# Prefill of the expert slot table: a 16-row constant tile in an overlaid SBUF region, filled by VectorE and sent in two DMAs

A Trainium2 kernel in raw Bass, reviewed for correctness before it was run.

## The reference

~~~python
import numpy as np
import jax
import jax.numpy as jnp
def _softmax(x, axis=-1):
    return jax.nn.softmax(x, axis=axis)
def _gelu(x):
    return jax.nn.gelu(x, approximate=True)
def _silu(x):
    return jax.nn.silu(x)
def _sigmoid(x):
    return jax.nn.sigmoid(x)
def _layernorm(x, axis=-1, eps=1e-05):
    m = jnp.mean(x, axis=axis, keepdims=True)
    v = jnp.var(x, axis=axis, keepdims=True)
    return (x - m) / jnp.sqrt(v + eps)
def _scatter_add(tgt, idx, src, axis=0):
    return tgt.at[idx].add(src)
def _segment_sum(src, seg, n):
    return jax.ops.segment_sum(src, seg, n)
kernel_name = 'mk_macaron_d1_jaxref_r8_33ad34'
def setup_inputs(seed: int=0):
    np.random.seed(seed)
    _w = jnp.asarray
    def _L0_attn_setup():
        import jax, jax.numpy as jnp
        import numpy as np
        D_MODEL = 256
        NUM_HEADS = 16
        HEAD_DIM = D_MODEL // NUM_HEADS
        SCALE = HEAD_DIM ** (-0.5)
        ALPHA = 1.0
        key = jax.random.key(seed)
        ks = jax.random.split(key, 9)
        B, T = (2, 256)
        s = 0.02
        w = lambda k: jax.random.normal(k, (D_MODEL, D_MODEL), jnp.float32) * s
        b = lambda k: jax.random.normal(k, (D_MODEL,), jnp.float32) * s
        return {'x': jax.random.normal(ks[0], (B, T, D_MODEL), jnp.float32), 'q_w': w(ks[1]), 'q_b': b(ks[2]), 'k_w': w(ks[3]), 'k_b': b(ks[4]), 'v_w': w(ks[5]), 'v_b': b(ks[6]), 'o_w': w(ks[7]), 'o_b': b(ks[8])}
    _L0_attn_in = _L0_attn_setup()
    def _L0_ffn_setup():
        import jax, jax.numpy as jnp
        import numpy as np
        TOPK = 2
        NORM_TOPK = True
        SCALE = 1.0
        EPS = 1e-09
        key = jax.random.key(seed)
        ks = jax.random.split(key, 9)
        h, i, E = (256, 128, 16)
        std = 0.02
        return {'x': jax.random.normal(ks[0], (1, 256, h), jnp.float32), 'Wr': jax.random.normal(ks[1], (E, h), jnp.float32) * std, 'bias': jnp.zeros((E,), jnp.float32), 'Wg': jax.random.normal(ks[2], (E, h, i), jnp.float32) * std, 'Wu': jax.random.normal(ks[3], (E, h, i), jnp.float32) * std, 'Wd': jax.random.normal(ks[4], (E, i, h), jnp.float32) * std, 'sWg': jax.random.normal(ks[5], (h, i), jnp.float32) * std, 'sWu': jax.random.normal(ks[6], (h, i), jnp.float32) * std, 'sWd': jax.random.normal(ks[7], (i, h), jnp.float32) * std}
    _L0_ffn_in = _L0_ffn_setup()
    _d = {'L0_attn_x': _L0_attn_in['x'], 'L0_attn_q_w': _L0_attn_in['q_w'], 'L0_attn_q_b': _L0_attn_in['q_b'], 'L0_attn_k_w': _L0_attn_in['k_w'], 'L0_attn_k_b': _L0_attn_in['k_b'], 'L0_attn_v_w': _L0_attn_in['v_w'], 'L0_attn_v_b': _L0_attn_in['v_b'], 'L0_attn_o_w': _L0_attn_in['o_w'], 'L0_attn_o_b': _L0_attn_in['o_b'], 'L0_ffn_Wr': _L0_ffn_in['Wr'], 'L0_ffn_bias': _L0_ffn_in['bias'], 'L0_ffn_Wg': _L0_ffn_in['Wg'], 'L0_ffn_Wu': _L0_ffn_in['Wu'], 'L0_ffn_Wd': _L0_ffn_in['Wd'], 'L0_ffn_sWg': _L0_ffn_in['sWg'], 'L0_ffn_sWu': _L0_ffn_in['sWu'], 'L0_ffn_sWd': _L0_ffn_in['sWd']}
    _x0 = _d['L0_attn_x']
    _d['L0_attn_x'] = jax.random.normal(jax.random.fold_in(jax.random.key(seed), 1), (2, 512, 256), dtype=_x0.dtype)
    del _x0
    return _d
def reference(L0_attn_x, L0_attn_q_w, L0_attn_q_b, L0_attn_k_w, L0_attn_k_b, L0_attn_v_w, L0_attn_v_b, L0_attn_o_w, L0_attn_o_b, L0_ffn_Wr, L0_ffn_bias, L0_ffn_Wg, L0_ffn_Wu, L0_ffn_Wd, L0_ffn_sWg, L0_ffn_sWu, L0_ffn_sWd):
    def _L0_attn_ref(x, q_w, q_b, k_w, k_b, v_w, v_b, o_w, o_b):
        import jax, jax.numpy as jnp
        import numpy as np
        D_MODEL = 256
        NUM_HEADS = 16
        HEAD_DIM = D_MODEL // NUM_HEADS
        SCALE = HEAD_DIM ** (-0.5)
        ALPHA = 1.0
        B, T, D = x.shape
        H, HD = (NUM_HEADS, HEAD_DIM)
        def proj_split(w, bias):
            y = x @ w.T + bias
            return y.reshape(B, T, H, HD).transpose(0, 2, 1, 3).reshape(B * H, T, HD)
        Q = proj_split(q_w, q_b)
        K = proj_split(k_w, k_b)
        V = proj_split(v_w, v_b)
        S = jnp.einsum('hid,hjd->hij', K, Q) * SCALE
        idx = jnp.arange(T)
        delta = idx[:, None] - idx[None, :]
        decay = jnp.where(delta < 0, 0.0, -delta.astype(jnp.float32) ** ALPHA)
        S = jnp.where(delta < 0, -jnp.inf, S) + decay
        C = jax.nn.softmax(S, axis=-1)
        attn = jnp.einsum('hij,hjd->hid', C, V)
        attn = attn.reshape(B, H, T, HD).transpose(0, 2, 1, 3).reshape(B, T, D)
        return attn @ o_w.T + o_b
    def _L0_ffn_ref(x, Wr, bias, Wg, Wu, Wd, sWg, sWu, sWd):
        import jax, jax.numpy as jnp
        import numpy as np
        TOPK = 2
        NORM_TOPK = True
        SCALE = 1.0
        EPS = 1e-09
        b, s, h = x.shape
        E = Wr.shape[0]
        xt = x.reshape(b * s, h)
        logits = xt @ Wr.T + bias
        probs = jax.nn.softmax(logits, axis=-1)
        topk_val, topk_idx = jax.lax.top_k(probs, TOPK)
        if NORM_TOPK:
            w = topk_val / (jnp.sum(topk_val, axis=-1, keepdims=True) + EPS)
        else:
            w = topk_val
        w = w * SCALE
        g = jnp.einsum('th,ehi->tei', xt, Wg)
        u = jnp.einsum('th,ehi->tei', xt, Wu)
        y = jnp.einsum('tei,eih->teh', jax.nn.silu(g) * u, Wd)
        oh = jax.nn.one_hot(topk_idx, E, dtype=x.dtype)
        routed = jnp.einsum('tke,tk,teh->th', oh, w, y)
        shared = jax.nn.silu(xt @ sWg) * (xt @ sWu) @ sWd
        return (routed + shared).reshape(b, s, h)
    x = L0_attn_x
    x = x + 0.5 * _L0_ffn_ref(_layernorm(x, axis=-1), L0_ffn_Wr, L0_ffn_bias, L0_ffn_Wg, L0_ffn_Wu, L0_ffn_Wd, L0_ffn_sWg, L0_ffn_sWu, L0_ffn_sWd)
    x = x + _L0_attn_ref(_layernorm(x, axis=-1), L0_attn_q_w, L0_attn_q_b, L0_attn_k_w, L0_attn_k_b, L0_attn_v_w, L0_attn_v_b, L0_attn_o_w, L0_attn_o_b)
    x = x + 0.5 * _L0_ffn_ref(_layernorm(x, axis=-1), L0_ffn_Wr, L0_ffn_bias, L0_ffn_Wg, L0_ffn_Wu, L0_ffn_Wd, L0_ffn_sWg, L0_ffn_sWu, L0_ffn_sWd)
    return x
_drawn_inputs = setup_inputs
def setup_inputs(seed=0):
    import zlib
    import numpy as np
    out = dict(_drawn_inputs(seed))
    spreads = {'L0_ffn_bias': (0.0, 0.8)}
    factors = {'L0_attn_q_w': 8.0,
     'L0_attn_q_b': 64.0,
     'L0_attn_k_w': 8.0,
     'L0_attn_k_b': 22.548,
     'L0_attn_v_b': 8.0,
     'L0_attn_o_b': 2.954,
     'L0_ffn_Wr': 7.39,
     'L0_ffn_Wg': 6.784,
     'L0_ffn_Wu': 6.694,
     'L0_ffn_Wd': 6.69,
     'L0_ffn_sWg': 4.845,
     'L0_ffn_sWu': 4.753,
     'L0_ffn_sWd': 4.769}
    for name, (base, spread) in spreads.items():
        noise = np.random.default_rng([zlib.crc32(name.encode()), seed]).standard_normal(out[name].shape)
        drawn = base * np.exp(spread * noise) if base else spread * noise
        out[name] = jnp.asarray(drawn.astype(out[name].dtype))
    for name, factor in factors.items():
        out[name] = (out[name] * factor).astype(out[name].dtype)
    return out
~~~

## The kernel before

This version passed the check below.

Parts that the change does not touch are left out, as marked.

~~~python
from contextlib import ExitStack
import concourse.bass as bass
from concourse import mybir
ALU = mybir.AluOpType
ACT = mybir.ActivationFunctionType
AX = mybir.AxisListType
F32 = mybir.dt.float32
F32R = mybir.dt.float32r
BF16 = mybir.dt.bfloat16
I32 = mybir.dt.int32
U32 = mybir.dt.uint32
P = 128
NEG = -3.0e38
def macaron_kernel(nc, x, q_w, k_w, v_w, o_w, qk_b, v_b, o_b, r_w, r_b, experts, masks, out):
    B, SEQ, D = x.shape
    E = experts.shape[0] - 1
    F = experts.shape[2] // 6
    N = B * SEQ
    NT = N // P
    KT = D // P
    NP_ = NT // 2
    H, HD = 16, 16
    QT = SEQ // P
    NB = (2 * N + E * (P - 1)) // P
    G = 4
    NG = B * H // G
    RING = 4
    XRING = 8
    PEEL = 5
    EPS_LN, EPS_TOP = 1e-5, 1e-9
    WE = KT * 2 * F + D
    GU = 2 * F
    XW = D + 1
    NOWHERE = 1 << 29
    STK = 6 * HD
    STM = STK + 2
    STD = STM + 6
    VW = HD + 1
# ... lines 39 to 41 left out
    slots_x = nc.dram_tensor("slots_x", (NB * P, XW), F32, kind="Internal").ap()
    results = nc.dram_tensor("results", (2 * 2 * N, D), F32, kind="Internal").ap()
    parts_d = nc.dram_tensor("parts_d", (2, KT, B, 3, P, SEQ), BF16, kind="Internal").ap()
    with ExitStack() as ctx:
        def sb(name, shape, dt=F32, to=ctx):
            return to.enter_context(nc.sbuf_tensor(name, shape, dt))
        def sem(name):
            return ctx.enter_context(nc.semaphore(name))
        bank = [ctx.enter_context(nc.psum_tensor(f"bank{i}", [P, 512], F32)) for i in range(8)]
        wh = sb("wh", [P, E + 1, WE], F32R)
        r0 = ExitStack()
        w_raw = sb("w_raw", [P, E + 1, WE], F32, r0)
        r0.close()
        wl = sb("wl", [P, E + 1, WE], F32R)
        rw = [sb(f"rw_{i}", [P, KT, E], F32R) for i in "hl"]
        rw_s = sb("rw_s", [P, KT, E])
        res = sb("res", [P, NT, D])
        xn = sb("xn", [P, NT, XW])
        att = xn
        to_row = sb("to_row", [P, 4, NT], I32)
        ident = sb("ident", [P, P])
        ident_b = sb("ident_b", [P, P], BF16)
# ... lines 64 to 69 left out
        warm = sb("warm", [P, 8])
        eps = sb("eps", [P, 1])
        dec = sb("dec", [P, SEQ])
        hide = sb("hide", [P, P], BF16)
        rows_k = sb("rows_k", [6, SEQ], BF16)
        rows_q = sb("rows_q", [8, SEQ], BF16)
        qkb = sb("qkb", [P, 2, KT])
        vb = sb("vb", [P, D])
        ob = sb("ob", [P, D])
        rb = sb("rb", [P, E])
        dn = sb("dn", [P, E])
        kk = sb("kk", [P, NT])
        lt = sb("lt", [P, E, E], BF16)
        bno = sb("bno", [1, NB])
        mx = sb("mx", [P, NT])
        rsum = sb("rsum", [P, NT])
        top = sb("top", [P, 2, NT])
        fst = sb("fst", [P, NT])
        gate = sb("gate", [P, 2, NT])
        nblk = sb("nblk", [P, E])
        base = sb("base", [P, E])
        incl = sb("incl", [1, E])
        bex = sb("bex", [1, NB])
        bexi = sb("bexi", [1, NB + 1], I32)
        slot = sb("slot", [P, 2, NT], U32)
        r1 = ExitStack()
        xnT = [sb(f"xnT_{i}", [P, KT, N], F32R, r1) for i in "hl"]
        r1.close()
        r1 = ExitStack()
        sb("below_wa", [P, 2 * KT * N], F32, r1)
        r0 = ExitStack()
        wa_raw = [sb(f"wa_raw{j}", [P, KT, D], F32, r0) for j in "qkv"]
        r0.close()
        wa_l = [sb(f"wa{j}_l", [P, KT, D], F32R, r1) for j in "qkv"]
        wa = [[sb(f"wa{j}_h", [P, KT, D], F32R, r1), wa_l[j]] for j in range(3)]
        r1.close()
        ct = [sb(f"ct{i}", [P, 1280]) for i in range(6)]
        r2 = ExitStack()
        r0 = ExitStack()
        place_k = sb("place_k", [6, SEQ], F32, r0)
        place_q = sb("place_q", [8, SEQ], F32, r0)
        r0.close()
        yg = [sb(f"yg{i}", [P, 2, D], F32, r2) for i in range(4)]
        r0 = ExitStack()
        yg += [sb(f"yg{i}", [P, 2, D], F32, r0) for i in range(4, NT)]
        r0.close()
        xb = [sb(f"xb{i}", [P, XW], F32, r2) for i in range(4)]
        yi = [sb(f"yi{i}", [P, 1], U32, r2) for i in range(2 * RING)]
        xT = [[sb(f"xT{j}_{i}", [P, KT, P], F32R, r2) for i in "hl"] for j in range(2)]
        sg = [sb(f"sg{i}", [P, F], F32, r2) for i in range(2)]
        hm = [sb(f"hm{i}", [P, F], F32, r2) for i in range(2)]
        hT = [[sb(f"hT{j}_{i}", [P, P], F32R, r2) for i in "hl"] for j in range(2)]
        ysb = [sb(f"ysb{i}", [P, D], F32, r2) for i in range(RING)]
        zeros = sb("zeros", [P, XW], F32, r2)
        lgT = sb("lgT", [E, N], F32, r2)
        lg = sb("lg", [P, NT, E], F32, r2)
        pr = sb("pr", [P, NT, E], F32, r2)
        tmp = sb("tmp", [P, NT, E], F32, r2)
        oh = sb("oh", [P, 2, NT, E], F32, r2)
        ohs = sb("ohs", [P, NT, E], BF16, r2)
        big = sb("big", [P, NB * E], F32, r2)
        iota_i = sb("iota_i", [P, 512], I32, r2)
        r2.close()
        r3 = ExitStack()
        sb("below_xo", [P, 4 * G * SEQ], BF16, r3)
        xo = [sb(f"xo_{i}", [P, KT, SEQ], F32R, r3) for i in "hl"]
        r3.close()
        stk_k, stk_q = [], []
        for i in range(3):
            stk_k.append(sb(f"stk_k{i}", [STD, G, SEQ], BF16))
            stk_q.append(sb(f"stk_q{i}", [STD, G, SEQ], BF16))
        r4 = ExitStack()
        negm = [sb(f"negm{i}", [P, 2, G * QT], BF16, r4) for i in range(2)]
        mmax = [sb(f"mmax{i}", [P, G * QT], F32, r4) for i in range(2)]
        mT = [sb(f"mT{i}", [2 * G * QT, P], BF16, r4) for i in range(2)]
        rc = sb("rc", [P, QT, G], F32, r4)
        r3 = ExitStack()
        pq = [sb(f"pq{i}", [P, 512], F32, r3) for i in range(2)]
        part = [sb(f"part{j}", [P, 3, SEQ], BF16, r3) for j in range(3)]
        for t in (0, NT // 2):
            part.append(xn[:, t:t + 4, :].rearrange("p t d -> p (t d)")[:, 0:3 * SEQ // 2].bitcast(BF16)
                        .rearrange("p (i t) -> p i t", i=3))
        r3.close()
        r3 = ExitStack()
        osb = [sb(f"osb{i}", [P, 512], F32, r3) for i in range(2)]
        wo_h = sb("wo_h", [P, KT, D], F32R, r3)
        r0 = ExitStack()
        wo_raw = sb("wo_raw", [P, KT, D], F32, r0)
        r0.close()
        wo = [wo_h, sb("wo_l", [P, KT, D], F32R, r3)]
        r3.close()
        r4.close()
        sb("below_v", [P, 3584], F32)
        r5 = ExitStack()
        V = sb("V", [P, NT, H * VW + 16], F32, r5)
        r5.close()
        xb += [sb(f"xb{i}", [P, XW]) for i in range(4, XRING)]
        s_x = [sem(f"s_x{r}") for r in range(NP_)]
        s_small = sem("s_small")
# ... lines 169 to 173 left out
        s_rw = sem("s_rw")
        s_zero = sem("s_zero")
        s_fill = sem("s_fill")
        s_dv = sem("s_dv")
        s_pool = sem("s_pool")
# ... lines 179 to 253 left out
        EARLY = 8
        NJ = NT + NB
        t_tiles = [(0,), (3, 1), (2,)]
        ct_at = {0: 0, 3: 512, 1: 640, 2: 1024}
        LEAD = 6
# ... lines 259 to 261 left out
        NH = B * H
        def three(eng, to, xs, ws, ins):
            terms = [(k, a, b) for k in range(KT) for a, b in ((0, 0), (0, 1), (1, 0))] if ins is None else ins
            for i, (k, a, b) in enumerate(terms):
                mm = eng.matmul(to, xs(k, a), ws(k, b), start=i == 0, stop=i == len(terms) - 1)
            return mm
        turns = [(n, r) for n in (0, 1) for r in range(NT // 2)]
        turns += [(2, 0), (2, 1), (3, 0), (3, 1), (2, 2), (2, 3), (3, 2), (3, 3)]
        def number(n, r):
            return turns.index((n, r)) + 1
        def turn_bank(n, r):
            return bank[r % 2 + (2 if n == 3 and r < 2 else 0)]
        def turned(n, r, i):
            to, at = (xo, 2 * P * r) if n == 2 and r < 2 else (xnT, 2 * P * r)
            return to[i][:, :, at:at + 2 * P]
        def landed(f, b):
            r = b % XRING
            return s_xb[r], 16 * (f * ((NB - r + XRING - 1) // XRING) + b // XRING + 1)
        def over_blocks(step):
            for b in range(NB + 3):
                step(b, [0 <= b - k < NB for k in range(4)])
        block = ctx.enter_context(nc.Block())
        @block.sync
        def _(sp):
            def load_x(r):
                sp.dma_start(res[:, 2 * r:2 * r + 2, :], x_v[:, 2 * r:2 * r + 2, :]).then_inc(s_x[r], 16)
            def load_expert(q):
                sp.dma_start(w_raw[:, order[q], :], experts[order[q]]).then_inc(s_w[q], 16)
            for r in range(NP_):
                load_x(r)
            sp.dma_start(rw_s[:], r_w).then_inc(s_rws, 16)
            sp.dma_start(rb[:], r_b.partition_broadcast(P)).then_inc(s_small, 16)
            sp.dma_start(qkb[:], qk_b).then_inc(s_small, 16)
            sp.dma_start(vb[:], v_b.partition_broadcast(P)).then_inc(s_small, 16)
            sp.dma_start(ob[:], o_b.partition_broadcast(P)).then_inc(s_small, 16)
            load_expert(0)
            sp.wait_ge(s_zero, 3)
            sp.dma_start(slots_x.rearrange("(p a) d -> p a d", p=P),
                         zeros[:, None, :].to_broadcast([P, NB, XW])).then_inc(s_fill, 16)
            at = SEQ + 1 + P
            sp.wait_ge(s_place, 2)
            for to in (place_k[0:3, :], place_q[5:8, :]):
                sp.dma_start(to[0:2, :], masks[0:2, at:at + SEQ]).then_inc(s_msk, 16)
                sp.dma_start(to[2:3, :], masks[6:7, at:at + SEQ]).then_inc(s_msk, 16)
            for q in range(1, EARLY + 3):
                load_expert(q)
            for q, (gate_sem, count) in zip(range(EARLY + 3, E + 1, 2), ((s_to, 2), (s_sc[0], 8 * NT), (s_to, 3))):
                sp.wait_ge(gate_sem, count)
                load_expert(q)
                load_expert(q + 1)
            def blocks(f):
                def load(b):
                    sp.dma_start(xb[b % XRING][:], slots_x[b * P:(b + 1) * P, :]).then_inc(s_xb[b % XRING], 16)
                for i in range(4):
                    sp.wait_ge(s_sc[i], 16 * NT // 2 * (f + 1))
                for b in range(XRING):
                    load(b)
                if f == 0:
                    for j, w in enumerate((q_w, k_w, v_w)):
                        sp.dma_start(wa_raw[j][:], w).then_inc(s_was[j], 16)
                    sp.dma_start(dec[:], masks[:, 0:SEQ]).then_inc(s_dcy, 16)
                for b in range(XRING, NB):
                    sp.wait_ge(s_xt, f * NB + b - XRING + 1)
                    sp.wait_ge(s_yi, f * NB + b - XRING + 1)
                    load(b)
            def load_results(f):
                for r in range(RING):
                    sp.wait_ge(s_ys[r], 16 * ((NB - r + RING - 1) // RING) * (f + 1))
                rows_v = results.rearrange("(f k t p) d -> f t p k d", f=2, k=2, p=P)
                for t in range(NT):
                    sp.dma_start(yg[t][:], rows_v[f, t]).then_inc(s_yg[t], 16)
            def attention():
                def store_parts(it):
                    sp.wait_ge(s_pl, it + 1)
                    c, m, op = it // 4, it // 2 % 2, it % 2
                    sp.dma_start(parts_d[op, m, c].rearrange("i p t -> p i t"), part[it % 5][:])\
                        .then_inc(s_pd[it], 16)
                def load_stacks(g):
# ... lines 340 to 346 left out
                    for op, stk in ((1, stk_k), (0, stk_q)):
                        row = 0
                        for a, n in ((0, 3), (1, 2), (2, 1)):
                            src = parts_d[op, hg // 2, c].rearrange("i (d h) t -> d i h t", d=HD)
                            src = src[:, :, hg % 2 * G:(hg % 2 + 1) * G, :].rearrange("d i h t -> d i (h t)")
                            src = src[:, a:a + 1, :].to_broadcast([HD, n, G * SEQ]) if op else src[:, 0:n, :]
                            dst = stk[g % 3][row:row + n * HD, :, :].rearrange("p h t -> p (h t)")
                            sp.dma_start(dst, src).then_inc(s_stk[g % 3], 16)
                            row += n * HD
                def decay_rows(i):
                    for to, own in ((stk_k[i][STM:STD, :, :], rows_k), (stk_q[i][STK:STD, :, :], rows_q)):
                        n = own.shape[0]
                        sp.dma_start(to, own[:, None, :].to_broadcast([n, G, SEQ])).then_inc(s_dec, 16)
                def store_maxima(g):
                    sp.wait_ge(s_mts, g + 1)
                    dst = stk_k[g % 3][STK:STM, :, :].rearrange("a u (i t) -> a (u i) t", t=P)
                    sp.dma_start(dst, mT[g % 2][:]).then_inc(s_mr[g % 2], 16)
                for it in (0, 1):
                    store_parts(it)
                load_stacks(0)
                for it in (2, 3, 4):
                    store_parts(it)
                load_stacks(1)
                sp.wait_ge(s_row, 2)
                for i in range(3):
                    decay_rows(i)
                for it in (5, 6, 7):
                    store_parts(it)
                store_maxima(0)
                load_stacks(2)
                store_maxima(1)
                for g in range(3, NG):
                    load_stacks(g)
                    store_maxima(g - 1)
                store_maxima(NG - 1)
            blocks(0)
            load_results(0)
            attention()
            blocks(1)
            load_results(1)
            for t in range(NT):
                sp.wait_ge(s_cmb, NT + t + 1)
                sp.dma_start(out_v[:, t, :], res[:, t, :]).then_inc(s_out, 16)
            sp.wait_ge(s_out, 16 * NT)
        @block.gpsimd
        def _(pool):
            steps = [0]
            def link(ins):
                steps[0] += 1
                ins.then_inc(s_pool, 1)
                pool.wait_ge(s_pool, steps[0])
            pool.memset(eps[:], EPS_LN).then_inc(s_zero, 1)
            pool.memset(zeros[:, 0:D], 0.0).then_inc(s_zero, 1)
            pool.memset(zeros[:, D:XW].bitcast(I32), NOWHERE).then_inc(s_zero, 1)
            link(pool.memset(place_k[:], -1.0))
            link(pool.memset(place_q[:], 1.0))
            pool.affine_select(out=place_k[:], in_=place_k[:], compare_op=ALU.not_equal, fill=-1.0 * P, base=-5,
                               pattern=[[0, SEQ]], channel_multiplier=1).then_inc(s_place, 1)
            pool.affine_select(out=place_q[:], in_=place_q[:], compare_op=ALU.not_equal, fill=1.0 * P, base=-4,
                               pattern=[[0, SEQ]], channel_multiplier=1).then_inc(s_place, 1)
            link(pool.memset(ident[:], 0.0))
            pool.affine_select(out=ident[:], in_=ident[:], compare_op=ALU.not_equal, fill=1.0, base=0,
                               pattern=[[-1, P]], channel_multiplier=1).then_inc(s_const, 1)
            link(pool.iota(iota_i[:, 0:E], pattern=[[-1, E]], base=E, channel_multiplier=0))
            link(pool.tensor_copy(dn[:], iota_i[:, 0:E]))
            link(pool.iota(iota_i[:, 0:NT], pattern=[[P, NT]], base=0, channel_multiplier=0))
            link(pool.tensor_copy(kk[:], iota_i[:, 0:NT]))
            link(pool.iota(iota_i[0:1, 0:NB], pattern=[[P, NB]], base=0, channel_multiplier=0))
            link(pool.tensor_copy(bno[:], iota_i[0:1, 0:NB]))
            link(pool.memset(lt[:], float(P)))
            link(pool.affine_select(out=lt[:], in_=lt[:], compare_op=ALU.is_gt, fill=0.0, base=0,
                                    pattern=[[1, E], [-1, E]], channel_multiplier=0))
            link(pool.memset(ones_b[:], 1.0))
            link(pool.affine_select(out=below_b[:], in_=ones_b[:], compare_op=ALU.is_gt, fill=0.0, base=0,
                                    pattern=[[1, P]], channel_multiplier=-1))
            pool.tensor_copy(ident_b[:], ident[:]).then_inc(s_const, 1)
            link(pool.iota(to_row[:], pattern=[[P, 4 * NT]], base=0, channel_multiplier=1))
            link(pool.memset(hide[:], 0.0))
            pool.affine_select(out=hide[:], in_=hide[:], compare_op=ALU.is_ge, fill=NEG, base=0,
                               pattern=[[1, P]], channel_multiplier=-1).then_inc(s_hide, 1)
            def scatter(f):
                for k in range(2):
                    for half in range(2):
                        tiles = range(half * NT // 2, (half + 1) * NT // 2)
                        if k:
                            pool.wait_ge(s_sc[half], 16 * len(tiles) * (f + 1))
                        elif half == 0:
                            pool.wait_ge(s_xn, NP_ * (2 * f + 1))
                        pool.tensor_copy(xn[:, tiles[0]:tiles[-1] + 1, D].bitcast(I32),
                                         to_row[:, 2 * f + k, tiles[0]:tiles[-1] + 1]).then_inc(s_to, 1)
                        pool.wait_ge(s_to, 4 * f + 2 * k + half + 1)
                        pool.wait_ge(s_slot, 2 * f + k + 1)
                        if f == 0 and k == 0 and half == 0:
                            pool.wait_ge(s_fill, 16)
                        for t in tiles:
                            where = bass.IndirectOffsetOnAxis(ap=slot[:, k, t:t + 1], axis=0)
                            pool.indirect_dma_start(slots_x, where, xn[:, t, :], None)\
                                .then_inc(s_sc[2 * k + half], 16)
            def scatter_results(f):
                def step(b, live):
                    if live[0]:
                        pool.wait_ge(*landed(f, b))
                        pool.tensor_copy(yi[b % (2 * RING)][:], xb[b % XRING][:, D:XW].bitcast(U32)).then_inc(s_yi, 1)
                    if live[3]:
                        c = b - 3
                        pool.wait_ge(s_ye, f * NB + c + 1)
                        pool.wait_ge(s_yi, f * NB + c + 1)
                        where = bass.IndirectOffsetOnAxis(ap=yi[c % (2 * RING)][:], axis=0)
                        pool.indirect_dma_start(results, where, ysb[c % RING][:], None, bounds_check=4 * N - 1,
                                                oob_is_err=False).then_inc(s_ys[c % RING], 16)
                over_blocks(step)
            pool.wait_ge(s_small, 64)
            pool.tensor_scalar(qkb[:, 0, :], qkb[:, 0, :], HD ** -0.5, None, ALU.mult).then_inc(s_qkb, 1)
            scatter(0)
            scatter_results(0)
            pool.wait_ge(s_xt, NB)
            pool.memset(V[:], 1.0).then_inc(s_vone, 1)
            for it in range(8):
                pool.wait_ge(s_pm, it + 1)
                pool.tensor_tensor(part[it % 5][:, 2, :], pq[it % 2][:], part[it % 5][:, 1, :], ALU.subtract)\
                    .then_inc(s_pl, 1)
            for t in range(NT):
                pool.tensor_tensor(res[:, t, :], res[:, t, :], ob[:], ALU.add).then_inc(s_resb, 1)
            for it in range(3, 8):
                pool.wait_ge(s_pd[it], 16)
            raw = wo_raw[:]
            pool.dma_start(raw, o_w).then_inc(s_wos, 16)
            pool.wait_ge(s_wos, 16)
            link(pool.tensor_copy(wo[0][:], raw))
            pool.tensor_tensor(wo[1][:], raw, wo[0][:].bitcast(F32), ALU.subtract).then_inc(s_wo, 1)
# ... lines 477 to 479 left out
        def _(act):
# ... lines 481 to 509 left out
                load_table(ACT.Exp)
                act.wait_ge(s_lg, f + 1)
                act.activation(pr[:], lg[:], ACT.Exp).then_inc(s_ex, 1)
                load_table(ACT.Silu)
                if f == 0:
                    for q in range(1, EARLY):
                        split_high(q)
                for i in range(NT + 2):
                    if i < NT:
                        hidden(f * NJ + i, (f * NJ + i) % 2, i < 2 and not f)
                    if 0 <= i - 1 < NT:
                        hidden_high(f * NJ + i - 1, (f * NJ + i - 1) % 2, i - 1 < 2 and not f)
                    if f == 0 and EARLY + i <= E:
                        split_high(EARLY + i)
                if f == 0:
                    act.wait_ge(s_msk, 64)
                    act.activation(rows_k[:], place_k[:], ACT.Copy).then_inc(s_row, 1)
                    act.activation(rows_q[:], place_q[:], ACT.Copy).then_inc(s_row, 1)
                def step(b, live):
                    j = f * NJ + NT + b
                    if live[0]:
                        act.wait_ge(s_xt, f * NB + b + 1)
                        if b < 2:
                            act.wait_ge(s_gu, j - 1)
                        act.activation(xT[b % 2][0][:], bank[b % 2][:, 0:D].rearrange("p (k t) -> p k t", k=KT),
                                       ACT.Copy).then_inc(s_xth, 1)
                    if live[1]:
                        hidden(j - 1, (j - 1) % 2, False)
                    if live[2]:
                        hidden_high(j - 2, j % 2, False)
                over_blocks(step)
                if f == 0:
                    for j in range(3):
                        act.wait_ge(s_was[j], 16)
                        act.activation(wa[j][0][:], wa_raw[j][:], ACT.Copy, scale=1.0 if j else HD ** -0.5)\
                            .then_inc(s_wah, 1)
            act.wait_ge(s_zero, 2)
            load_table(ACT.Sqrt)
            for r in range(NP_ + 2):
                if r < NP_:
                    deviation(0, r)
                if r == 2:
                    act.wait_ge(s_rws, 16)
                    act.activation(rw[0][:], rw_s[:], ACT.Copy).then_inc(s_rw, 1)
                if r >= 2:
                    turn_high(0, r - 2)
            split_high(0)
            logits_out(0, 0)
            logits_out(0, 1)
            ffn(0)
            def part_high(it):
                m, op = it // 2 % 2, it % 2
                act.wait_ge(s_qk, it + 1)
                if it >= 5:
                    act.wait_ge(s_pd[it - 5], 16)
                act.activation(part[it % 5][:, 0, :], bank[2 + it % 2][:], ACT.Identity, bias=qkb[:, op, m:m + 1])\
                    .then_inc(s_ph, 1)
            load_table(ACT.Sqrt)
            act.wait_ge(s_qkb, 1)
            for r in range(3):
                deviation(1, r)
                if r < 2:
                    turn_high(1, r)
            def part_middle(it):
                act.wait_ge(s_pr, it + 1)
                act.activation(part[it % 5][:, 1, :], pq[it % 2][:], ACT.Copy).then_inc(s_pm, 1)
            part_high(0)
            part_high(1)
            part_middle(0)
            deviation(1, 3)
            turn_high(1, 2)
            part_high(2)
            part_middle(1)
# ... lines 583 to 624 left out
        def _(pe):
# ... lines 626 to 635 left out
            def gate_up(j, par, first, xs, ws):
                if not first:
                    pe.wait_ge(s_hm, j - 1)
                three(pe, bank[2 + par][:, 0:GU], xs, ws, None).then_inc(s_gu, 1)
            def hidden_turn(j, par, first):
                pe.wait_ge(s_hm, j + 1)
# ... lines 642 to 648 left out
            def logits(n, r):
                pe.wait_ge(s_tlo, number(n, r))
                mm = three(pe, bank[4 + r // 2][0:E, r % 2 * 2 * P:(r % 2 + 1) * 2 * P],
                           lambda k, a: rw[a][:, k, :],
                           lambda k, b: xnT[b][:, k, 2 * r * P:2 * (r + 1) * P], None)
                if r % 2:
                    mm.then_inc(s_rt, 1)
# ... lines 656 to 730 left out
            def v_products(tiles):
                for t in tiles:
                    if t >= QT:
                        pe.wait_ge(s_v, t - QT + 1)
                    three(pe, bank[v_bank[t]][:, 0:D], rows(t), lambda k, b: wa[2][b][:, k, :], None)\
                        .then_inc(s_vp, 1)
            def qk_product(it):
# ... lines 738 to 740 left out
                three(pe, bank[2 + it % 2][:], lambda k, a: wa[op][a][:, k, m * P:(m + 1) * P],
                      lambda k, b: xnT[b][:, k, c * SEQ:(c + 1) * SEQ], None).then_inc(s_qk, 1)
            def score(n, i):
                g, u, num = n // G, n % G, QT * n + QT - 1 - i
# ... lines 745 to 750 left out
            def scores_t(n, i):
# ... lines 752 to 762 left out
                n_d = len(tiles)
                pe.matmul(to[:, 0:n_d * P], ident_b[:], hide[:, None, :].to_broadcast([P, n_d, P]), start=False,
                          stop=True, skip_group_check=True).then_inc(s_st, 1)
            def maxima_turn(g):
# ... lines 767 to 817 left out
            def project(t):
                if t >= 2:
                    pe.wait_ge(s_res2, t - 1)
                own = (lambda k, a: xo[a][:, k, t * P:(t + 1) * P]) if t < QT else rows(t)
                three(pe, bank[o_bank[t // QT][t % 2]][:, 0:D], own, lambda k, b: wo[b][:, k, :], None)\
                    .then_inc(s_o, 1)
            for n in range(G - LEAD, NH + G):
# ... lines 825 to 876 left out
        def _(dve):
# ... lines 878 to 905 left out
            def over_e(a):
                return a.unsqueeze(2).to_broadcast([P, NT, E])
            def over_t(a):
                return a[:, None, :].to_broadcast([P, NT, E])
            def route(f):
                dve.wait_ge(s_lr, 2 * f + 2)
# ... lines 912 to 936 left out
                cnt = big[:, 0:E * NT].rearrange("p (e k) -> p e k", k=NT)
                link(tt(cnt, bank[4][:, 0:E].unsqueeze(2).to_broadcast([P, E, NT]),
                        kk[:, None, :].to_broadcast([P, E, NT]), ALU.is_gt))
                link(red(nblk[:], cnt, AX.X, ALU.add))
                before = big[:, 0:E * E].rearrange("p (e g) -> p e g", g=E)
                link(tt(before, nblk[:, None, :].to_broadcast([P, E, E]), lt[:], ALU.mult))
                link(red(base[:], before, AX.X, ALU.add))
                dve.wait_ge(s_rk, f + 1)
# ... lines 945 to 950 left out
                ends = big[0:1, 0:NB * (E - 1)].rearrange("p (b e) -> p b e", e=E - 1)
                link(tt(ends, incl[:, None, 0:E - 1].to_broadcast([1, NB, E - 1]),
                        bno[:].unsqueeze(2).to_broadcast([1, NB, E - 1]), ALU.is_le))
                with nc.allow_low_precision(reason="sums of whole numbers, exact in float32"):
                    link(red(bex[:], ends, AX.X, ALU.add))
                dve.tensor_scalar(bexi[:, 0:NB], bex[:], float(WE), None, ALU.mult).then_inc(s_bex, 1)
                link(tt(top[:], top[:], rsum[:, None, :].to_broadcast([P, 2, NT]), ALU.mult))
                link(tt(fst[:], top[:, 0, :], top[:, 1, :], ALU.add))
                link(dve.tensor_scalar(fst[:], fst[:], EPS_TOP, None, ALU.add))
                link(dve.reciprocal(rsum[:], fst[:]))
                link(dve.scalar_tensor_tensor(out=gate[:], in0=top[:], scalar=0.5,
                                              in1=rsum[:, None, :].to_broadcast([P, 2, NT]),
                                              op0=ALU.mult, op1=ALU.mult))
            def times_up(j, par, first):
# ... lines 965 to 990 left out
                        dve.wait_ge(s_xth, f * NB + b + 1)
                        dve.tensor_tensor(xT[b % 2][1][:], bank[b % 2][:, 0:D].rearrange("p (k t) -> p k t", k=KT),
                                          xT[b % 2][0][:].bitcast(F32), ALU.subtract).then_inc(s_xtl, 1)
                    if live[1]:
                        times_up(j - 1, (j - 1) % 2, b - 1 >= 2)
                    if live[2]:
                        hidden_low(j - 2, j % 2)
                    if live[3]:
                        r = (b - 3) % RING
                        dve.wait_ge(s_y, j - 2)
                        if f or b - 3 >= RING:
                            dve.wait_ge(s_ys[r], 16 * ((NB - r + RING - 1) // RING * f + (b - 3) // RING))
                        dve.tensor_copy(ysb[r][:], bank[6 + (j - 3) % 2][:, 0:D]).then_inc(s_ye, 1)
                over_blocks(step)
                dve.wait_ge(s_ysh, NT * (f + 1))
                if f == 0:
                    for j in range(3):
                        dve.wait_ge(s_wah, j + 1)
                        dve.scalar_tensor_tensor(out=wa[j][1][:], in0=wa_raw[j][:], scalar=1.0 if j else HD ** -0.5,
                                                 in1=wa[j][0][:].bitcast(F32), op0=ALU.mult, op1=ALU.subtract)\
                            .then_inc(s_wap, 1)
            def combine(f, r, ks=(0, 1)):
                for k in ks:
                    for t in (2 * r, 2 * r + 1):
                        if k == 0:
                            dve.wait_ge(s_yg[t], 16 * (f + 1))
                        else:
                            dve.wait_ge(s_cm0, NT * f + t + 1)
                        dve.scalar_tensor_tensor(out=res[:, t, :], in0=yg[t][:, k, :],
                                                 scalar=gate[:, k, t:t + 1], in1=res[:, t, :], op0=ALU.mult,
                                                 op1=ALU.add).then_inc((s_cm0, s_cmb)[k], 1)
            def loaded(r):
                dve.wait_ge(s_x[r], 16)
            def router_low():
                dve.wait_ge(s_rw, 1)
                dve.tensor_tensor(rw[1][:], rw_s[:], rw[0][:].bitcast(F32), ALU.subtract).then_inc(s_rw, 1)
            for r in range(NP_ + 2):
                if r < NP_:
                    loaded(r)
                    statistics(r)
                if 1 <= r <= NP_:
                    normal_rows(0, r - 1)
                if r == NP_:
                    router_low()
                if r >= 2:
                    turn_low(0, r - 2)
            split_low(0)
            ffn(0)
            def part_rest(it):
                m, op = it // 2 % 2, it % 2
                dve.wait_ge(s_ph, it + 1)
                if it >= 2:
                    dve.wait_ge(s_pl, it - 1)
                dve.scalar_tensor_tensor(out=pq[it % 2][:], in0=bank[2 + it % 2][:], scalar=qkb[:, op, m:m + 1],
                                         in1=part[it % 5][:, 0, :], op0=ALU.add, op1=ALU.subtract)\
                    .then_inc(s_pr, 1)
            def v_rows(tiles):
                for t in tiles:
                    dve.wait_ge(s_vp, t + 1)
                    to = V[:, t, 0:H * VW].rearrange("p (h w) -> p h w", w=VW)[:, :, 0:HD]
                    dve.tensor_tensor(to, bank[v_bank[t]][:, 0:D].rearrange("p (h w) -> p h w", w=HD),
                                      vb[:].rearrange("p (h w) -> p h w", w=HD), ALU.add).then_inc(s_v, 1)
            combine(0, 0)
            dve.wait_ge(s_cmb, 2)
            statistics(0)
            combine(0, 1)
            normal_rows(1, 0)
            dve.wait_ge(s_cmb, 4)
            statistics(1)
            combine(0, 2, (0,))
            normal_rows(1, 1)
            turn_low(1, 0)
            combine(0, 2, (1,))
# ... lines 1064 to 1088 left out
            def negated(g):
                if g >= 2:
                    dve.wait_ge(s_mt, g - 1)
                dve.wait_ge(s_max, QT * G * (g + 1))
                link(dve.tensor_scalar(negm[g % 2][:, 0, :], mmax[g % 2][:], -1.0, None, ALU.mult))
                dve.scalar_tensor_tensor(out=negm[g % 2][:, 1, :], in0=mmax[g % 2][:], scalar=-1.0,
                                         in1=negm[g % 2][:, 0, :], op0=ALU.mult, op1=ALU.subtract)\
                    .then_inc(s_nm, 1)
            def normalise(g):
# ... lines 1098 to 1104 left out
                to = att[:, c * QT:(c + 1) * QT, hg * G * HD:(hg + 1) * G * HD].rearrange("p i (u w) -> p i u w", w=HD)
                dve.tensor_tensor(to, src[:, :, :, 0:HD], rc[:].unsqueeze(3).to_broadcast([P, QT, G, HD]), ALU.mult)\
                    .then_inc(s_att, 1)
            def maxima_out(n):
# ... lines 1109 to 1166 left out
_INS = ["x", "q_w", "k_w", "v_w", "o_w", "qk_b", "v_b", "o_b", "r_w", "r_b", "experts", "masks"]
def _by_partition(a):
    return a.reshape(-1, P, a.shape[1]).transpose(1, 0, 2)
def _masks():
    import numpy as np
    p, c = np.arange(P)[:, None], np.arange(512)[None]
    behind = np.where(c - 384 <= p, c - 384.0 - p, NEG)
    diagonal = np.where(p <= c[:, :P], p - 1.0 * c[:, :P], NEG)
    rows = np.zeros((P, 512))
    tile = c[0] // P
    rows[0] = -(c[0] % P + 1)
# ... lines 1178 to 1184 left out
def kernel(**inputs):
# ... lines 1186 to 1194 left out
    given["qk_b"] = np.stack([_heads_inside(a[f"attn_{i}_b"]).reshape(-1, P) for i in "qk"]).transpose(2, 0, 1)
    g, u, d = (np.concatenate([a[f"ffn_W{i}"], a[f"ffn_sW{i}"][None]]) for i in "gud")
    n = len(g)
    gu = np.stack([w.reshape(n, -1, P, w.shape[2]) for w in (g, u)], axis=3)
# ... lines 1199 to 1203 left out
    for name in _INS:
        arrays[f"in_{name}"] = v = np.ascontiguousarray(given[name])
        args.append(nc.dram_tensor(f"in_{name}", v.shape, mybir.dt.from_np(v.dtype), kind="ExternalInput").ap())
    args.append(nc.dram_tensor("out", given["x"].shape, F32, kind="ExternalOutput").ap())
# ... lines 1208 to 1211 left out
~~~

## The change

The fill of `slots_x` previously read one 257-word row through a zero-step broadcast. The change builds a real tile of 16 rows per partition so that each partition's share is sent as two long contiguous copies of 16 and 15 rows. The tile takes SBUF at the address that `ct` uses only in attention, and its memsets move from GpSimd to VectorE. The counts on `s_zero` and `s_fill` are adapted to the new producers and the second DMA.

~~~diff
--- before.py
+++ after.py
@@ -102,8 +102,11 @@
         r0.close()
         wa_l = [sb(f"wa{j}_l", [P, KT, D], F32R, r1) for j in "qkv"]
         wa = [[sb(f"wa{j}_h", [P, KT, D], F32R, r1), wa_l[j]] for j in range(3)]
         r1.close()
+        r6 = ExitStack()
+        zeros = sb("zeros", [P, 16, XW], F32, r6)
+        r6.close()
         ct = [sb(f"ct{i}", [P, 1280]) for i in range(6)]
         r2 = ExitStack()
         r0 = ExitStack()
         place_k = sb("place_k", [6, SEQ], F32, r0)
@@ -119,9 +122,8 @@
         sg = [sb(f"sg{i}", [P, F], F32, r2) for i in range(2)]
         hm = [sb(f"hm{i}", [P, F], F32, r2) for i in range(2)]
         hT = [[sb(f"hT{j}_{i}", [P, P], F32R, r2) for i in "hl"] for j in range(2)]
         ysb = [sb(f"ysb{i}", [P, D], F32, r2) for i in range(RING)]
-        zeros = sb("zeros", [P, XW], F32, r2)
         lgT = sb("lgT", [E, N], F32, r2)
         lg = sb("lg", [P, NT, E], F32, r2)
         pr = sb("pr", [P, NT, E], F32, r2)
         tmp = sb("tmp", [P, NT, E], F32, r2)
@@ -294,11 +296,12 @@
             sp.dma_start(qkb[:], qk_b).then_inc(s_small, 16)
             sp.dma_start(vb[:], v_b.partition_broadcast(P)).then_inc(s_small, 16)
             sp.dma_start(ob[:], o_b.partition_broadcast(P)).then_inc(s_small, 16)
             load_expert(0)
+            rows_of = slots_x.rearrange("(p a) d -> p a d", p=P)
             sp.wait_ge(s_zero, 3)
-            sp.dma_start(slots_x.rearrange("(p a) d -> p a d", p=P),
-                         zeros[:, None, :].to_broadcast([P, NB, XW])).then_inc(s_fill, 16)
+            sp.dma_start(rows_of[:, 0:16, :], zeros[:]).then_inc(s_fill, 16)
+            sp.dma_start(rows_of[:, 16:NB, :], zeros[:, 0:NB - 16, :]).then_inc(s_fill, 16)
             at = SEQ + 1 + P
             sp.wait_ge(s_place, 2)
             for to in (place_k[0:3, :], place_q[5:8, :]):
                 sp.dma_start(to[0:2, :], masks[0:2, at:at + SEQ]).then_inc(s_msk, 16)
@@ -395,10 +398,8 @@
                 steps[0] += 1
                 ins.then_inc(s_pool, 1)
                 pool.wait_ge(s_pool, steps[0])
             pool.memset(eps[:], EPS_LN).then_inc(s_zero, 1)
-            pool.memset(zeros[:, 0:D], 0.0).then_inc(s_zero, 1)
-            pool.memset(zeros[:, D:XW].bitcast(I32), NOWHERE).then_inc(s_zero, 1)
             link(pool.memset(place_k[:], -1.0))
             link(pool.memset(place_q[:], 1.0))
             pool.affine_select(out=place_k[:], in_=place_k[:], compare_op=ALU.not_equal, fill=-1.0 * P, base=-5,
                                pattern=[[0, SEQ]], channel_multiplier=1).then_inc(s_place, 1)
@@ -436,9 +437,9 @@
                                          to_row[:, 2 * f + k, tiles[0]:tiles[-1] + 1]).then_inc(s_to, 1)
                         pool.wait_ge(s_to, 4 * f + 2 * k + half + 1)
                         pool.wait_ge(s_slot, 2 * f + k + 1)
                         if f == 0 and k == 0 and half == 0:
-                            pool.wait_ge(s_fill, 16)
+                            pool.wait_ge(s_fill, 32)
                         for t in tiles:
                             where = bass.IndirectOffsetOnAxis(ap=slot[:, k, t:t + 1], axis=0)
                             pool.indirect_dma_start(slots_x, where, xn[:, t, :], None)\
                                 .then_inc(s_sc[2 * k + half], 16)
@@ -542,9 +543,9 @@
                     for j in range(3):
                         act.wait_ge(s_was[j], 16)
                         act.activation(wa[j][0][:], wa_raw[j][:], ACT.Copy, scale=1.0 if j else HD ** -0.5)\
                             .then_inc(s_wah, 1)
-            act.wait_ge(s_zero, 2)
+            act.wait_ge(s_zero, 1)
             load_table(ACT.Sqrt)
             for r in range(NP_ + 2):
                 if r < NP_:
                     deviation(0, r)
@@ -1023,8 +1024,10 @@
                 dve.wait_ge(s_x[r], 16)
             def router_low():
                 dve.wait_ge(s_rw, 1)
                 dve.tensor_tensor(rw[1][:], rw_s[:], rw[0][:].bitcast(F32), ALU.subtract).then_inc(s_rw, 1)
+            dve.memset(zeros[:, :, 0:D], 0.0).then_inc(s_zero, 1)
+            dve.memset(zeros[:, :, D:XW].bitcast(I32), NOWHERE).then_inc(s_zero, 1)
             for r in range(NP_ + 2):
                 if r < NP_:
                     loaded(r)
                     statistics(r)
~~~

## The check

The check is the build for the chip, then a run in the instruction-level simulator with its race detector on. The run must end, and the outputs must be finite and agree with the reference within bounds. The ways it can end:

A. it passes
B. a data race: two accesses to the same memory (SBUF, PSUM or DRAM) that nothing orders, a PSUM bank conflict among them
C. a semaphore race: a wait that different increments can meet, or an increment or clear that is not ordered with a wait and can change what the wait sees
D. deadlock or hang: instructions wait on each other for ever, whether the build finds the cycle, the simulator stops, or the run times out
E. NaN or inf turns up in an output or on the way
F. wrong values: finite, but they differ from the reference by more than the check allows
G. a read of memory that was never written or still holds another tile's data, or an access out of bounds
H. the build refuses the kernel: no space, an operand or instruction that the hardware rules do not allow, or a check of the builder such as low-precision accumulation
I. the chip stops the program with an error

## The review, before the run

**Semaphore `s_zero`.** Before, GpSimd made all three increments in order: `eps`, then two for `zeros`. ScalarE's wait for 2 therefore implied that `eps` was written.

Now GpSimd makes one, `pool.memset(eps[:], EPS_LN).then_inc(s_zero, 1)`, and VectorE makes two after its `zeros` memsets. Nothing orders the two engines. SP's `sp.wait_ge(s_zero, 3)` needs all three and is sound.

ScalarE's `act.wait_ge(s_zero, 1)` is not. Either GpSimd's increment or VectorE's first one can meet it. If VectorE's comes first, ScalarE goes on to `deviation(0, 0)` with `eps` possibly unwritten.

In likely timing the one-column `eps` memset wins. VectorE's first memset covers 16 × 256 = 4096 elements, about 4.3 µs at one element per cycle. That is luck of timing, not an ordering. VectorE's increments also come with no order against ScalarE's wait. All of this happens in the first few microseconds.

**Placement of `zeros`.** `xnT` is two tiles of 2 × 1024 × 4 = 8192 bytes, and its stack is closed. `below_wa` is a 16384-byte placeholder over exactly that space, and it is closed too. `r6` therefore starts where `xnT` starts.

`zeros` takes 16 × 257 × 4 = 16448 bytes. It covers all of `xnT` and 64 bytes of the first `wa` tile. It shares space with `ct0` to `ct3`, but `xnT` is live much earlier than `ct`.

`turned(0, r, i)` selects `xnT`. ScalarE's `turn_high(0, r - 2)` and VectorE's `turn_low(0, r - 2)` write it in the first loop. The fill DMAs read `zeros` after `s_zero` reaches 3 and move 31 × 128 × 1028 bytes, about 4.1 MB, so they take more than 10 µs.

The only visible wait for their end is GpSimd's `pool.wait_ge(s_fill, 32)`, just before the scatter. No shown line makes the turns wait on `s_fill`, and the diff adds none. This is a second real fault: layernorm data can overwrite the source of the fill, including the `NOWHERE` index column. It comes later than the `s_zero` fault, because the turns need statistics, normalised rows and a PE pass first.

**Memset against turn.** VectorE issues the memsets before `normal_rows`, and the turns depend on `normal_rows`. The write of `zeros` is therefore ordered before the writes of `xnT`. Only the DMA read is left open.

**`s_fill`.** Two DMAs of 16 each and one wait for 32, the full total. Safe.

**Shapes.** NB = (2048 + 16 × 127) // 128 = 31, so 16 + 15 rows cover every slot. Source and destination slices match in both copies. Safe.

**Dtypes.** `zeros[:, :, D:XW].bitcast(I32)` is a 4-byte view with a legal stride. 1 << 29 is a power of two, so fp32 holds it exactly. Safe.

**Space.** The new tile ends inside the 30720 bytes that `ct` takes anyway. Removing the old row shortens `r2`. No overflow.

**Shift of later `r2` tiles.** `lgT` through `iota_i` move down by about 1 KB. They still lie under the `below_v` span, now beneath `mT`, `rc`, `pq`, `part`, `osb` and `wo`. `lgT` now also meets `mT` and `rc`. In round 0 these uses are far apart. In round 1 the last `normalise` reads `rc` near the first `logits_out(1, ·)`; the left-out lines decide that, and the risk looks small.

**Deadlock.** VectorE's memsets wait for nothing, SP's wait reaches exactly 3, and GpSimd's reaches exactly 32. No cycle.

**Numerics.** The arithmetic is unchanged. Wrong values could only follow from the two ordering faults.

**Least trusted place.** `act.wait_ge(s_zero, 1)`, on a semaphore that two unordered engines now increment. The overlay of `zeros` on `xnT` is close behind. The semaphore fault is reached first in time. If the detector accepts that wait, the first failure is the data race between the fill DMA and the `xnT` writes.

A 0.03, B 0.41, C 0.51, D 0.01, E 0.01, F 0.01, G 0.01, H 0.01, I 0.00

Forecast: C

## The result

The version failed with a semaphore race.

~~~text
SemaphoreRace: Activation (I-1053) waits for semaphore $127 s_zero >= 1, which can be met by Pool (I-407) (incremented it to 1) and also by DVE (I-5906) (incremented it to 2), DVE (I-5907) (incremented it to 3): on hardware the wait may pass after either.
~~~

## The repair

A later version passed the same check. Against the failing version:

~~~diff
--- before.py
+++ after.py
@@ -98,19 +98,20 @@
         r1 = ExitStack()
         sb("below_wa", [P, 2 * KT * N], F32, r1)
         r0 = ExitStack()
         wa_raw = [sb(f"wa_raw{j}", [P, KT, D], F32, r0) for j in "qkv"]
         r0.close()
         wa_l = [sb(f"wa{j}_l", [P, KT, D], F32R, r1) for j in "qkv"]
         wa = [[sb(f"wa{j}_h", [P, KT, D], F32R, r1), wa_l[j]] for j in range(3)]
         r1.close()
         r6 = ExitStack()
-        zeros = sb("zeros", [P, 16, XW], F32, r6)
+        sb("below_zeros", [P, 2 * KT * N], F32, r6)
+        zeros = sb("zeros", [P, 11, XW], F32, r6)
         r6.close()
         ct = [sb(f"ct{i}", [P, 1280]) for i in range(6)]
         r2 = ExitStack()
         r0 = ExitStack()
         place_k = sb("place_k", [6, SEQ], F32, r0)
         place_q = sb("place_q", [8, SEQ], F32, r0)
         r0.close()
         yg = [sb(f"yg{i}", [P, 2, D], F32, r2) for i in range(4)]
         r0 = ExitStack()
@@ -169,18 +170,20 @@
         s_x = [sem(f"s_x{r}") for r in range(NP_)]
         s_small = sem("s_small")
         s_rws = sem("s_rws")
         s_const = sem("s_const")
         s_w = [sem(f"s_w{q}") for q in range(E + 1)]
         s_whi = sem("s_whi")
         s_wlo_v = sem("s_wlo_v")
         s_rw = sem("s_rw")
         s_zero = sem("s_zero")
+        s_eps = sem("s_eps")
+        s_rb = sem("s_rb")
         s_fill = sem("s_fill")
         s_dv = sem("s_dv")
         s_pool = sem("s_pool")
         s_mv = sem("s_mv")
         s_dev = sem("s_dev")
         s_xn = sem("s_xn")
         s_tr = sem("s_tr")
         s_thi = sem("s_thi")
         s_tlo = sem("s_tlo")
@@ -286,27 +289,27 @@
         @block.sync
         def _(sp):
             def load_x(r):
                 sp.dma_start(res[:, 2 * r:2 * r + 2, :], x_v[:, 2 * r:2 * r + 2, :]).then_inc(s_x[r], 16)
             def load_expert(q):
                 sp.dma_start(w_raw[:, order[q], :], experts[order[q]]).then_inc(s_w[q], 16)
             for r in range(NP_):
                 load_x(r)
             sp.dma_start(rw_s[:], r_w).then_inc(s_rws, 16)
-            sp.dma_start(rb[:], r_b.partition_broadcast(P)).then_inc(s_small, 16)
+            sp.dma_start(rb[:], r_b.partition_broadcast(P)).then_inc(s_rb, 16)
+            load_expert(0)
+            rows_of = slots_x.rearrange("(p a) d -> p a d", p=P)
+            sp.wait_ge(s_zero, 2)
+            for a, n in ((0, 11), (11, 10), (21, 10)):
+                sp.dma_start(rows_of[:, a:a + n, :], zeros[:, 0:n, :]).then_inc(s_fill, 16)
             sp.dma_start(qkb[:], qk_b).then_inc(s_small, 16)
             sp.dma_start(vb[:], v_b.partition_broadcast(P)).then_inc(s_small, 16)
             sp.dma_start(ob[:], o_b.partition_broadcast(P)).then_inc(s_small, 16)
-            load_expert(0)
-            rows_of = slots_x.rearrange("(p a) d -> p a d", p=P)
-            sp.wait_ge(s_zero, 3)
-            sp.dma_start(rows_of[:, 0:16, :], zeros[:]).then_inc(s_fill, 16)
-            sp.dma_start(rows_of[:, 16:NB, :], zeros[:, 0:NB - 16, :]).then_inc(s_fill, 16)
             at = SEQ + 1 + P
             sp.wait_ge(s_place, 2)
             for to in (place_k[0:3, :], place_q[5:8, :]):
                 sp.dma_start(to[0:2, :], masks[0:2, at:at + SEQ]).then_inc(s_msk, 16)
                 sp.dma_start(to[2:3, :], masks[6:7, at:at + SEQ]).then_inc(s_msk, 16)
             for q in range(1, EARLY + 3):
                 load_expert(q)
             for q, (gate_sem, count) in zip(range(EARLY + 3, E + 1, 2), ((s_to, 2), (s_sc[0], 8 * NT), (s_to, 3))):
                 sp.wait_ge(gate_sem, count)
@@ -392,19 +395,19 @@
                 sp.dma_start(out_v[:, t, :], res[:, t, :]).then_inc(s_out, 16)
             sp.wait_ge(s_out, 16 * NT)
         @block.gpsimd
         def _(pool):
             steps = [0]
             def link(ins):
                 steps[0] += 1
                 ins.then_inc(s_pool, 1)
                 pool.wait_ge(s_pool, steps[0])
-            pool.memset(eps[:], EPS_LN).then_inc(s_zero, 1)
+            pool.memset(eps[:], EPS_LN).then_inc(s_eps, 1)
             link(pool.memset(place_k[:], -1.0))
             link(pool.memset(place_q[:], 1.0))
             pool.affine_select(out=place_k[:], in_=place_k[:], compare_op=ALU.not_equal, fill=-1.0 * P, base=-5,
                                pattern=[[0, SEQ]], channel_multiplier=1).then_inc(s_place, 1)
             pool.affine_select(out=place_q[:], in_=place_q[:], compare_op=ALU.not_equal, fill=1.0 * P, base=-4,
                                pattern=[[0, SEQ]], channel_multiplier=1).then_inc(s_place, 1)
             link(pool.memset(ident[:], 0.0))
             pool.affine_select(out=ident[:], in_=ident[:], compare_op=ALU.not_equal, fill=1.0, base=0,
                                pattern=[[-1, P]], channel_multiplier=1).then_inc(s_const, 1)
@@ -432,39 +435,39 @@
                         if k:
                             pool.wait_ge(s_sc[half], 16 * len(tiles) * (f + 1))
                         elif half == 0:
                             pool.wait_ge(s_xn, NP_ * (2 * f + 1))
                         pool.tensor_copy(xn[:, tiles[0]:tiles[-1] + 1, D].bitcast(I32),
                                          to_row[:, 2 * f + k, tiles[0]:tiles[-1] + 1]).then_inc(s_to, 1)
                         pool.wait_ge(s_to, 4 * f + 2 * k + half + 1)
                         pool.wait_ge(s_slot, 2 * f + k + 1)
                         if f == 0 and k == 0 and half == 0:
-                            pool.wait_ge(s_fill, 32)
+                            pool.wait_ge(s_fill, 48)
                         for t in tiles:
                             where = bass.IndirectOffsetOnAxis(ap=slot[:, k, t:t + 1], axis=0)
                             pool.indirect_dma_start(slots_x, where, xn[:, t, :], None)\
                                 .then_inc(s_sc[2 * k + half], 16)
             def scatter_results(f):
                 def step(b, live):
                     if live[0]:
                         pool.wait_ge(*landed(f, b))
                         pool.tensor_copy(yi[b % (2 * RING)][:], xb[b % XRING][:, D:XW].bitcast(U32)).then_inc(s_yi, 1)
                     if live[3]:
                         c = b - 3
                         pool.wait_ge(s_ye, f * NB + c + 1)
                         pool.wait_ge(s_yi, f * NB + c + 1)
                         where = bass.IndirectOffsetOnAxis(ap=yi[c % (2 * RING)][:], axis=0)
                         pool.indirect_dma_start(results, where, ysb[c % RING][:], None, bounds_check=4 * N - 1,
                                                 oob_is_err=False).then_inc(s_ys[c % RING], 16)
                 over_blocks(step)
-            pool.wait_ge(s_small, 64)
+            scatter(0)
+            pool.wait_ge(s_small, 48)
             pool.tensor_scalar(qkb[:, 0, :], qkb[:, 0, :], HD ** -0.5, None, ALU.mult).then_inc(s_qkb, 1)
-            scatter(0)
             scatter_results(0)
             pool.wait_ge(s_xt, NB)
             pool.memset(V[:], 1.0).then_inc(s_vone, 1)
             for it in range(8):
                 pool.wait_ge(s_pm, it + 1)
                 pool.tensor_tensor(part[it % 5][:, 2, :], pq[it % 2][:], part[it % 5][:, 1, :], ALU.subtract)\
                     .then_inc(s_pl, 1)
             for t in range(NT):
                 pool.tensor_tensor(res[:, t, :], res[:, t, :], ob[:], ALU.add).then_inc(s_resb, 1)
@@ -538,19 +541,19 @@
                         hidden(j - 1, (j - 1) % 2, False)
                     if live[2]:
                         hidden_high(j - 2, j % 2, False)
                 over_blocks(step)
                 if f == 0:
                     for j in range(3):
                         act.wait_ge(s_was[j], 16)
                         act.activation(wa[j][0][:], wa_raw[j][:], ACT.Copy, scale=1.0 if j else HD ** -0.5)\
                             .then_inc(s_wah, 1)
-            act.wait_ge(s_zero, 1)
+            act.wait_ge(s_eps, 1)
             load_table(ACT.Sqrt)
             for r in range(NP_ + 2):
                 if r < NP_:
                     deviation(0, r)
                 if r == 2:
                     act.wait_ge(s_rws, 16)
                     act.activation(rw[0][:], rw_s[:], ACT.Copy).then_inc(s_rw, 1)
                 if r >= 2:
                     turn_high(0, r - 2)
@@ -906,19 +909,19 @@
                 dve.tensor_tensor(turned(n, r, 1), src, turned(n, r, 0).bitcast(F32), ALU.subtract).then_inc(s_tlo, 1)
             def over_e(a):
                 return a.unsqueeze(2).to_broadcast([P, NT, E])
             def over_t(a):
                 return a[:, None, :].to_broadcast([P, NT, E])
             def route(f):
                 dve.wait_ge(s_lr, 2 * f + 2)
                 if f == 0:
                     dve.wait_ge(s_const, 2)
-                    dve.wait_ge(s_small, 64)
+                    dve.wait_ge(s_rb, 16)
                 tt, red = dve.tensor_tensor, dve.tensor_reduce
                 link(tt(lg[:], bank[6][:, 0:NT * E].rearrange("p (t e) -> p t e", e=E), over_t(rb[:]), ALU.add))
                 link(red(mx[:], lg[:], AX.X, ALU.max))
                 tt(lg[:], lg[:], over_e(mx[:]), ALU.subtract).then_inc(s_lg, 1)
                 dve.wait_ge(s_ex, f + 1)
                 for k in range(2):
                     src = pr
                     if k:
                         link(dve.scalar_tensor_tensor(out=lg[:].rearrange("p t e -> p (t e)"),
~~~

## Which parts matter

Each of these was run through the same check:

- only the part of the repair at lines 107 to 107 (from `zeros = sb("zeros", [P, 16, XW], F32, r6)`) of the failing version: was refused by the build ("AssertionError: in_.size() = 361856, out.size() = 526336 in_.shape = (128, 11, 257), out.shape = (128, 16, 257) /   line 1212, in kernel: macaron_kernel(nc, *args) /   line 287, in macaron_kernel: @block.sync")
- the repair without its part at lines 107 to 107 (from `zeros = sb("zeros", [P, 16, XW], F32, r6)`) of the failing version: failed with a data race ("RaceCondition: Single-core race (core 0) / WRITE(xnT_h) without proper synchronization with prior op READ(zeros) that updates None to 16, but this WRITE only waited on None >= 0. The prior op is SDMA packets on HWDGE queue of SP (qSPDynamicHW) engines 0,1,2,3,4,5,6,7,8,9,10,11,12,13,14,15 (#7 on engine 0). / Prior Instruction I-60 :  SP DMACopy wait:S[s_zero]>=2 out=[dt.float32@slots_x_set:[[7967, 128], [1, 2827]]] in=[dt.float32@zeros_set:[[4112, 128], [1, 2827]]] queue=qSPDynamicHW mode=Copy oob_is_err=True cce_op=AluOpType.bypass single_packet=False a")
- the repair without its part at lines 299 to 303 (from `load_expert(0)`) of the failing version: was refused by the build ("AssertionError: in_.size() = 361856, out.size() = 526336 in_.shape = (128, 11, 257), out.shape = (128, 16, 257) /   line 1219, in kernel: macaron_kernel(nc, *args) /   line 289, in macaron_kernel: @block.sync")
- the repair without its part at lines 401 to 441 (from `pool.memset(eps[:], EPS_LN).then_inc(s_zero, 1)`) of the failing version: failed with a semaphore race ("SemaphoreRace: SP (I-60) waits for semaphore $127 s_zero >= 2, which can be met by Pool (I-408) (incremented it to 1), DVE (I-5907) (incremented it to 2) and also by DVE (I-5907) (incremented it to 2), DVE (I-5908) (incremented it to 3): on hardware the wait may pass after either.")
- the repair without its part at lines 459 to 461 (from `pool.wait_ge(s_small, 64)`) of the failing version: deadlocked ("DeadlockException: Deadlock detected! / simulate(): machine quiescent with 8 timeline(s) still parked — deadlock: /   core 0 I-1121: parked on SemWait { wait: SyncWait { sync_type: semaphore, id: 118, ant_name: Some("s_w11"), wait_mode: sem_ge_imm, wait_value: Some(16), wait_reg: None }, receive_overhead_ns: 8 }")
- the repair without its part at lines 547 to 915 (from `act.wait_ge(s_zero, 1)`) of the failing version: failed with a data race ("RaceCondition: Single-core race (core 0) / READ(eps) without proper synchronization with prior op WRITE(eps) which is Pool instruction #5, but this READ is only synchronized with Pool instructions through #4. / Prior Instruction I-408 :  PL Memset out=[dt.float32@eps_set:[[1, 128], [1, 1]]] mode=Const constant=925353388  update:S[s_eps]++1")

## Why

The fault is one semaphore with two producers that nothing orders. In the failing version GpSimd runs `pool.memset(eps[:], EPS_LN).then_inc(s_zero, 1)`. VectorE runs `dve.memset(zeros[:, :, 0:D], 0.0).then_inc(s_zero, 1)` and then the memset of the index column, which increments it once more. Each stands at or near the head of its own engine's stream, and neither engine waits for the other.

`s_zero` thus goes from 0 to 3, but which engine makes the first step is open. ScalarE waits with `act.wait_ge(s_zero, 1)`, and either GpSimd's increment or VectorE's first one can meet that. Before the change all three increments came from GpSimd in program order, with `eps` first, so a low count implied `eps`.

The message says this with numbers. In the run Pool (I-407), the only GpSimd increment of `s_zero`, took it to 1. DVE (I-5906) and (I-5907) took it to 2 and 3. The check objects although the intended increment came first. SP's `sp.wait_ge(s_zero, 3)` is sound, because 3 is the sum of all increments.

The cure is the split. `s_eps` is declared, the `eps` memset increments it, and ScalarE waits with `act.wait_ge(s_eps, 1)`. That leaves `s_zero` to VectorE alone, so SP waits for 2. This is a real ordering, not a silencing of the check.

Two runs show that both ends are needed:
- With the GpSimd part left out, SP's new wait for 2 becomes ambiguous and a SemaphoreRace is reported on it.
- With the ScalarE part left out, the wait sits on a semaphore that only VectorE raises, and the tool reports READ(eps) without synchronization with Pool's WRITE(eps). So `eps` is what the wait has to protect.

A second, separate fault lay behind the first. `zeros` was allocated where `xnT` lies, and nothing held the writes of `xnT` until the fill DMAs had read it. The repair without its part at line 107 fails with WRITE(xnT_h) against READ(zeros) by the SP fill.

`sb("below_zeros", [P, 2 * KT * N], F32, r6)` skips the 16384 bytes of `xnT`. The tile shrinks to 11 rows: 11 × 257 × 4 = 11308 bytes, which ends at 27692, inside the 30720 bytes of `ct`. Sixteen rows would end at 32832.

The tile now lies over the `wa` tiles. Their loads come after SP's waits on `s_sc`, whose scatters follow GpSimd's wait on `s_fill`.

Eleven rows force three DMAs (11 + 10 + 10 = 31) and a wait for 48. Mixing the old and the new shape is what the two build refusals show.

The `s_rb` semaphore, the new order of SP's small loads and moving `scatter(0)` ahead of the `s_small` wait have nothing to do with either fault. They need consistent counts. `s_small` now reaches 48.

With the old `pool.wait_ge(s_small, 64)` kept, GpSimd stops there for ever, ahead of `scatter(0)`. SP stands at its gate `s_to` >= 2 before `load_expert(11)`, and in the code shown `s_to` is raised only inside `scatter`, which GpSimd has not reached. Hence the waiter parked on `s_w11`.

The parts of the repair that bear on the two faults are the `s_eps` split with SP's wait for 2, the placeholder, and the 11-row tile with its three DMAs and the wait for 48 (not run by themselves). No run shows the `s_eps` split alone. No run shows the overlay fault in the unrepaired version, which stopped at the semaphore first.

## On a chip

It could do harm: the Trainium skill's overview page says that engines run in parallel and meet only through semaphores, so VectorE's increment could let ScalarE pass before `eps` is written, and the square-root pass would then use stale bytes as its epsilon. By the code that is unlikely in practice, because the `eps` memset is one column at the head of GpSimd's stream and VectorE's first memset covers 4096 elements per partition. Nothing shown ran it on a chip.

## The review in hindsight

The review named the cause and chose the right letter. The deciding step was to ask of each wait on `s_zero` which increments could meet it, now that two engines raise it: "Either GpSimd's increment or VectorE's first one can meet it." It separated this from SP's wait for 3, which needs every increment, and it did not let the probable timing, with `eps` first, count as an order. The tool reports just that case: Pool came first, and the wait was still refused.

Its second suspicion, the overlay of `zeros` on `xnT` with no wait on `s_fill` before the turns, was also real. The repair without its line 107 part fails with exactly that pair of accesses. It also got the sequence right, in that the semaphore was reached first. Its check that the tile fits under `ct` was correct for the placement it had.

## What to carry to other kernels

When a producer moves to another engine, revisit every wait on its semaphore. For a wait for less than the sum of all increments, ask whether the same increments must always be the ones that meet it; if not, one remedy is to give each producer its own semaphore. When a tile is laid over another tile's memory, find the wait that holds the new writer until the last reader is done, and remember that a DMA still reads its source after it has been issued. When a semaphore is split, recount every wait on both halves, since a total left too high never arrives.
